# A change to a kernel

A Trainium2 kernel in raw Bass. Each change is traced through the code before it is run; then its result is given, and at the end why.

## The inputs

The reference program's inputs, by name, type and shape:

~~~text
L0_attn_x: float32 [16, 256, 128]
L0_attn_in_proj_w: float32 [772, 128]
L0_attn_conv_w: float32 [512, 4]
L0_attn_conv_b: float32 [512]
L0_attn_dt_bias: float32 [4]
L0_attn_A_log: float32 [4]
L0_attn_D: float32 [4]
L0_attn_norm_w: float32 [256]
L0_attn_out_proj_w: float32 [128, 256]
L0_attn_ln_w: float32 [128]
L0_attn_ln_b: float32 [128]
L0_ffn_w_q: float32 [128, 512]
L0_ffn_w_k: float32 [128, 512]
L0_ffn_w_gate: float32 [128, 64]
L0_ffn_value_experts: float32 [8, 8, 128, 64]
L0_ffn_output_experts: float32 [8, 8, 64, 128]
L1_attn_Wq: float32 [128, 128]
L1_attn_bq: float32 [128]
L1_attn_Wk: float32 [128, 128]
L1_attn_bk: float32 [128]
L1_attn_Wv: float32 [128, 128]
L1_attn_bv: float32 [128]
L1_attn_gamma: float32 [128]
L1_attn_beta: float32 [128]
L1_ffn_phi: float32 [128, 64, 32]
L1_ffn_W: float32 [64, 128, 128]
L1_ffn_b: float32 [64, 128]
~~~

## The kernel

This version passes the check below. Parts that the changes do not touch are left out, as marked.

~~~python
# ... lines 1 to 4 stand in the diff
F32R = mybir.dt.float32r
BF16 = mybir.dt.bfloat16
I32 = mybir.dt.int32
ALU = mybir.AluOpType
ACT = mybir.ActivationFunctionType
AX = mybir.AxisListType
NB, L, D = 16, 256, 128
P = 128
C = L // P
NH, HD = 4, 64
DI = NH * HD
NCH = (DI + 2 * D) // P
TAPS = 4
EPS = 1e-5
HB, DH, NE = 8, 64, 8
HP = HB // 2
SCALE = DH ** -0.5
NEG = -3.0e38
SCB = 3
HL = 16
WL = D // HL
SHIFT = 0.21
NX, NS = 64, 32
S = NX * NS
SB = S // P
XB = P // NS
TT = NB * C
BK, BB = 4, NB // 4
RSQRT_SEED = float(0x5F3759DF)
RSQRT_STEPS = 3
RSQRT_OPS = 3 + 4 * RSQRT_STEPS
LOG1P_TERMS = 7
def wait(eng, sem, value):
    if not isinstance(value, int) or value > 0:
        eng.wait_ge(sem, value)
def newton(pool, wait_apart, done, k, source, var, scale, eps, v, h, y, t):
    wait_apart(pool, source)
    pool.tensor_scalar(v[:], var, scale, eps, ALU.mult, ALU.add).then_inc(done, 1)
    wait_apart(pool, (done, k + 1))
    pool.tensor_scalar(h[:], v[:], -0.5, None, ALU.mult).then_inc(done, 1)
    pool.tensor_scalar(y[:].bitcast(I32), v[:].bitcast(I32), -0.5, RSQRT_SEED,
                       ALU.mult, ALU.add).then_inc(done, 1)
    for s in range(RSQRT_STEPS):
        wait(pool, done, k + 3 + 4 * s)
        pool.tensor_tensor(t[:], y[:], y[:], ALU.mult).then_inc(done, 1)
# ... lines 50 to 55 left out
def build(nc, x, xT, in_wT, conv_w, conv_b, dt_bias, A_log, Dh, norm_w, out_wT, ln_w, ln_b,
          w_q, w_k, w_gate, v_exp, o_exp, WqkvT, bq, bk, bv, gamma, beta, phi, W, b_exp,
          ident, causal, neg_blocks, strict_low, upper, head_of, rot, cosT, sinT, w8,
          out):
    x3_dram = nc.dram_tensor("x3_tok", (NB * L, D), F32, kind="Internal").ap()
    x3T_dram = nc.dram_tensor("x3_T", (D, NB * L), F32, kind="Internal").ap()
    ctx = ExitStack()
    with ctx:
        x3_stored = ctx.enter_context(nc.semaphore("x3_stored"))
        token_blocks(nc, ctx, x, xT, in_wT, conv_w, conv_b, dt_bias, A_log, Dh, norm_w, out_wT, ln_w, ln_b,
                     w_q, w_k, w_gate, v_exp, o_exp, WqkvT, bq, bk, bv, gamma, beta,
                     ident, causal, neg_blocks, strict_low, upper, head_of, rot, cosT, sinT, w8,
                     x3_dram, x3T_dram, x3_stored)
        soft_experts(nc, ctx, x3_dram, x3T_dram, x3_stored, phi, W, b_exp, ident, out)
def row(ap, n):
    return ap.rearrange("(a n) -> a n", a=1).to_broadcast([P, n])
def token_blocks(nc, kept, x, xT, in_wT, conv_w, conv_b, dt_bias, A_log, Dh, norm_w, out_wT, ln_w, ln_b,
                 w_q, w_k, w_gate, v_exp, o_exp, WqkvT, bq, bk, bv, gamma, beta,
                 ident, causal, neg_blocks, strict_low, upper, head_of, rot, cosT, sinT, w8,
                 x3_dram, x3T_dram, x3_stored):
    with ExitStack() as ctx:
        def sb(name, shape, dt=F32):
            return ctx.enter_context(nc.sbuf_tensor(name, [P] + shape, dt))
        def sem(name):
            return kept.enter_context(nc.semaphore(name))
        id_f = sb("id_f", [P])
# ... lines 82 to 134 left out
        sp = sb("sp", [TT, NH])
# ... lines 136 to 138 left out
        xt_in = sb("xt_in", [2, L])
# ... lines 140 to 184 left out
        on = sb("on", [C, HB * DH])
# ... lines 186 to 211 left out
        bank = [ctx.enter_context(nc.psum_tensor(f"bk{i}", [P, C, 512], F32)) for i in (0, 2)]
        ps_v = bank
        ps_s = [bank[k // 2][:, k % 2, :] for k in range(SCB)]
        ps_o = ctx.enter_context(nc.psum_tensor("ps_o", [P, C, 512], F32))
        ps_a = ctx.enter_context(nc.psum_tensor("ps_a", [P, 512], F32))
        ps_c = ctx.enter_context(nc.psum_tensor("ps_c", [P, 512], F32))
        ready = sem("ready")
        x_all_in = sem("x_all_in")
        oe_in = sem("oe_in")
        prep = sem("prep")
        prep_act = sem("prep_act")
        dt_ps = sem("dt_ps")
        soft = sem("soft")
        soft_act = sem("soft_act")
        x_in_sem = [sem(f"x_in_sem{u}") for u in range(2)]
        names = """a_step a_xbc_ps a_cin a_conv a_th a_xbc a_z_ps a_tz a_sz a_am a_seg_ps a_lx a_mx a_xt_ps a_xd
# ... lines 228 to 232 left out
            c_x3t_ps c_x3t c_x3""".split()
        q = {n: sem(n) for n in names}
        norms = {n: {k: sem(f"{n}_{k}") for k in ("moments", "rstd", "rows")}
# ... lines 236 to 238 left out
        CONSTS = [(id_f, ident), (causal_s, causal), (negb_f, neg_blocks), (low_s, strict_low), (upp_s, upper),
# ... lines 240 to 242 left out
        ROWS = [(dtb, dt_bias, NH), (alog, A_log, NH), (d_h, Dh, NH), (lnw, ln_w, D), (lnb, ln_b, D),
                (bv_s, bv, D), (gam, gamma, D), (bet, beta, D)]
        COLS = [(bq_s, bq), (bk_s, bk)]
        READY = 16 * (len(CONSTS) + len(ROWS) + len(COLS))
        PREP = 15
        PREP_ACT = 5
        def wait_apart(eng, *waits):
            for _, v in waits:
                eng.compute_val(v)
            eng.wait_ge(ready, READY)
            for s, v in waits:
                wait(eng, s, v)
# ... lines 255 to 269 left out
        def scale_rows(dve, n, src, dst, b):
            wait(dve, norms[n]["rstd"], RSQRT_OPS * (b + 1))
            for c in range(C):
                dve.tensor_scalar(dst[:, c, :], src[:, c, :], nbuf[n][1][:, c, 0:1], rstd_of(n)[:, c:c + 1],
                                  ALU.subtract, ALU.mult).then_inc(norms[n]["rows"], 1)
        block = ctx.enter_context(nc.Block())
        @block.sync
        def _(sp):
            sp.dma_start(x_all, xT).then_inc(x_all_in, 16)
            for dst, src in CONSTS:
                sp.dma_start(dst[:], src).then_inc(ready, 16)
            for dst, src, n in ROWS:
                sp.dma_start(dst[:], row(src, n)).then_inc(ready, 16)
            for dst, src in COLS:
                sp.dma_start(dst[:], src.rearrange("(p a) -> p a", a=1)).then_inc(ready, 16)
            sp.wait_ge(dt_ps, 1)
            sp.dma_start(oe[:], o_exp).then_inc(oe_in, 16)
            def load(b, u):
                for v in (b - 1, C * (b - 1), b * L):
                    sp.compute_val(v)
# ... lines 290 to 293 left out
                sp.dma_start(xt_in[:, u, :], xT[:, bass.ds(b * L, L)]).then_inc(x_in_sem[u], 16)
                sp.dma_start(x_in[:, u, :, :], x[bass.ds(b * L, L), :].rearrange("(c p) d -> p c d", p=P)
                             ).then_inc(x_in_sem[u], 16)
            def store(b):
                for v in (b + 1, b * L):
                    sp.compute_val(v)
                sp.wait_ge(x_all_in, 16)
                wait(sp, q["c_x3"], b + 1)
                sp.dma_start(x3_dram[bass.ds(b * L, L), :].rearrange("(c p) d -> p c d", p=P), x3[:]
# ... lines 303 to 305 left out
                sp.dma_start(x3T_dram[:, bass.ds(b * L, L)], x3T[:]).then_inc(x3_stored, 16)
# ... lines 307 to 309 left out
            with sp.Fori(1, NB // 2 - 1) as pair:
                for u in range(2):
                    load(2 * pair + u + 1, 1 - u)
                    store(2 * pair + u - 2)
# ... lines 314 to 318 left out
        def _(pe):
            def mm3(ps, lh, ll, rh, rl, first=True, last=True):
                pe.matmul(ps, lh, rh, start=first, stop=False, skip_group_check=True)
                pe.matmul(ps, lh, rl, start=False, stop=False, skip_group_check=True)
                return pe.matmul(ps, ll, rh, start=False, stop=last, skip_group_check=True)
            def a_xbc(b, u, r, half):
# ... lines 325 to 329 left out
                for j in range(2):
                    ch = DI + (2 * half + j) * P
                    last = pe.matmul(ps_a[:, j * L:(j + 1) * L], in_w[:, ch:ch + P], xt_in[:, u, :],
                                     start=True, stop=True, skip_group_check=True)
                last.then_inc(q["a_xbc_ps"], 1)
            def a_z(b, u):
# ... lines 336 to 338 left out
                for c in range(C):
                    last = pe.matmul(ps_a[:, c * DI:(c + 1) * DI], xt_in[:, u, c * P:(c + 1) * P], in_w[:, 0:DI],
# ... lines 341 to 350 left out
            def a_xt(b):
                wait(pe, q["a_xbc"], b + 1)
                wait(pe, q["a_lx"], C * b + 2)
                for c in range(C):
                    for j in range(2):
                        last = pe.transpose(ps_a[:, c * DI + j * P:c * DI + (j + 1) * P],
                                            xbc[:, j, c * P:(c + 1) * P], id_f[:])
                last.then_inc(q["a_xt_ps"], 1)
            def a_bg(b):
                wait(pe, q["a_xd"], 2 * b + 2)
                pe.transpose(ps_a[:, 0:P], xbc[:, 2, 0:P], id_f[:])
# ... lines 362 to 385 left out
            def a_yt(b, more):
                wait(pe, q["a_yg"], b + 1)
                if more:
                    wait(pe, q["a_cin"], 2 * b + 4)
                for j in range(2):
                    for c in range(C):
                        last = pe.transpose(ps_a[:, j * L + c * P:j * L + (c + 1) * P],
                                            yg[:, c, j * P:(j + 1) * P], id_f[:])
# ... lines 394 to 401 left out
            def a_x1t(b, u):
                wait(pe, q["a_x1"], b + 1)
                for c in range(C):
                    last = pe.transpose(ps_a[:, c * P:(c + 1) * P], x1[:, u, c, :], id_f[:])
# ... lines 406 to 432 left out
            def b_oht(b):
                wait(pe, q["b_gate"], 7 * b + 7)
                wait(pe, q["b_x2t"], b)
                pe.transpose(ps_o[:, 1, P:2 * P], oh[:].rearrange("p c h e -> p (c h e)"), id_f[:]
# ... lines 437 to 450 left out
            def b_turn(b, h):
# ... lines 452 to 454 left out
                for k in range(3):
                    last = pe.transpose(ps_v[1][:, 1, k * P:(k + 1) * P], pr[:, h % 2, k, :], id_f[:])
# ... lines 457 to 469 left out
            def b_ot(b):
                for c in range(C):
                    wait(pe, q["b_on"], C * b + c + 1)
                    for hp in range(HP):
                        last = pe.transpose(ps_v[0][:, hp // 2, (hp % 2) * L + c * P:(hp % 2) * L + (c + 1) * P],
                                            on[:, c, hp * P:(hp + 1) * P], id_f[:])
                last.then_inc(q["b_ot_ps"], 1)
            def b_mask(b, e):
# ... lines 478 to 484 left out
                for hp in range(HP):
                    for c in range(C):
                        rows = slice(64 * c, 64 * c + 64)
                        last = pe.matmul(ps_v[k][:, c, hp * P:(hp + 1) * P],
                                         pick[rows, hp, e, :, :].rearrange("p a k -> p (a k)"), ohT[rows, :],
# ... lines 490 to 498 left out
            def b_oat(b):
                wait(pe, q["b_oa"], b + 1)
                for c in range(C):
                    last = pe.transpose(ps_o[:, 1, c * P:(c + 1) * P], oa[:, c * P:(c + 1) * P], id_f[:])
                last.then_inc(q["b_oat_ps"], 1)
            def b_x2t(b, u, more):
                wait(pe, norms["lnB"]["rows"], C * (b + 1))
                if more:
                    wait(pe, q["b_eg"], b + 2)
                for c in range(C):
                    last = pe.transpose(ps_o[:, 1, L + c * P:L + (c + 1) * P], x2[:, u, c, :], id_f[:])
# ... lines 510 to 528 left out
            def c_krt(b):
                wait(pe, q["c_qr"], 3 * b + 3)
                for c in range(C):
                    last = pe.transpose(ps_c[:, c * P:(c + 1) * P], qr[:, 1, c * P:(c + 1) * P], id_f[:])
# ... lines 533 to 548 left out
            def c_x3t(b):
                wait(pe, q["c_x3"], b + 1)
                for c in range(C):
                    last = pe.transpose(ps_c[:, c * P:(c + 1) * P], x3[:, c, :], id_f[:])
                last.then_inc(q["c_x3t_ps"], 1)
            pe.wait_ge(x_all_in, 16)
            pe.wait_ge(ready, READY)
# ... lines 556 to 564 left out
            def slot(r, u, a, b, c, more):
# ... lines 566 to 601 left out
                for h in range(HB):
# ... lines 603 to 610 left out
                    if more and h == 5:
# ... lines 612 to 620 left out
                if more:
                    a_xbc(t + 1, 1 - u, r1, 1)
                if a:
                    a_yt(t, more)
# ... lines 625 to 642 left out
            with pe.Fori(1, NB // 2 - 1) as pair:
                for u in range(2):
                    slot(pair, u, True, True, True, True)
# ... lines 646 to 650 left out
        def _(act):
            def copy(dst, src):
                return nc.scalar.activation(dst, src, ACT.Copy)
# ... lines 654 to 758 left out
            act.wait_ge(ready, READY)
# ... lines 760 to 766 left out
            def slot(r, u, a, b, c, more):
# ... lines 768 to 796 left out
                for h in range(HB):
# ... lines 798 to 803 left out
                    if more and h == 5:
# ... lines 805 to 807 left out
                if more:
# ... lines 809 to 815 left out
                if more:
# ... lines 817 to 824 left out
            with act.Fori(1, NB // 2 - 1) as pair:
                for u in range(2):
                    slot(pair, u, True, True, True, True)
# ... lines 828 to 832 left out
        def _(dve):
            V = nc.vector
            def a_steps(b):
                wait_apart(dve, (q["a_xd"], 2 * b), (q["a_bg_ps"], b), (q["a_am"], C * b))
                V.tensor_copy(dt_b[:], dt_all[:, bass.ds(b * C, C), :]).then_inc(q["a_step"], 1)
                V.tensor_copy(a_b[:], a_all[:, bass.ds(b * C, C), :]).then_inc(q["a_step"], 1)
# ... lines 839 to 906 left out
            def a_res(b, u):
# ... lines 908 to 910 left out
                V.tensor_scalar(V_r[:], V_r[:], 0.5, None, ALU.mult).then_inc(norms["rms"]["rows"], 1)
                wait(dve, norms["rms"]["rows"], b + 1)
# ... lines 913 to 919 left out
            def a_ln1(b):
                scale_rows(dve, "ln1", ra, na, b)
                wait(dve, norms["ln1"]["rows"], C * (b + 1))
# ... lines 923 to 929 left out
            def a_ln2(b, u):
                wait(dve, norms["lnB"]["rows"], C * (b - 1))
                wait(dve, norms["ln2"]["rstd"], RSQRT_OPS * (b + 1))
                for c in range(C):
                    ins = V.tensor_scalar(x1[:, u, c, :], na[:, c, :], nbuf["ln2"][1][:, c, 0:1],
                                          rstd_of("ln2")[:, c:c + 1], ALU.subtract, ALU.mult)
                ins.then_inc(q["a_x1"], 1)
            def a_x1l(b, u):
                wait(dve, q["a_x1h"], b + 1)
                V.tensor_tensor(x1L[:, u, :], ps_a[:, 0:L], x1H[:, u, :].bitcast(F32), ALU.subtract
# ... lines 940 to 1057 left out
            def c_ln(b):
                scale_rows(dve, "lnC", rc2, ncn, b)
                wait(dve, norms["lnC"]["rows"], C * (b + 1))
# ... lines 1061 to 1066 left out
            def c_x3(b):
                wait(dve, norms["lnD"]["rstd"], RSQRT_OPS * (b + 1))
                wait(dve, x3_stored, 32 * b)
                for c in range(C):
                    ins = V.tensor_scalar(x3[:, c, :], n2[:, c, :], nbuf["lnD"][1][:, c, 0:1],
                                          rstd_of("lnD")[:, c:c + 1], ALU.subtract, ALU.mult)
                ins.then_inc(q["c_x3"], 1)
            dve.wait_ge(ready, READY)
            V.tensor_copy(id_b[:], id_f[:]).then_inc(prep, 1)
# ... lines 1076 to 1083 left out
            V.tensor_tensor(idfold[:], id_f[:, 0:64], id_f[:, 64:128], ALU.add).then_inc(prep, 1)
# ... lines 1085 to 1090 left out
            for n, (lo, full, hi) in enumerate(((wqL, wq_f, wqH), (wkL, wk_f, wkH), (wgL, wg_f, wgH))):
                dve.wait_ge(prep_act, n + 1)
                V.tensor_tensor(lo[:], full[:], hi[:].bitcast(F32), ALU.subtract).then_inc(prep, 1)
            dve.wait_ge(prep_act, 4)
            V.tensor_tensor(veL[:].rearrange("p e n -> p (e n)"), ve_f[:],
                            veH[:].rearrange("p e n -> p (e n)").bitcast(F32), ALU.subtract).then_inc(prep, 1)
# ... lines 1097 to 1126 left out
            def slot(r, u, a, b, c, more):
# ... lines 1128 to 1156 left out
                for h in range(HB):
# ... lines 1158 to 1171 left out
                    if more and h == 7:
# ... lines 1173 to 1177 left out
                for e in range(NE):
# ... lines 1179 to 1182 left out
                    if more and e == 1:
# ... lines 1184 to 1186 left out
                    if more and e == 3:
# ... lines 1188 to 1192 left out
                if more:
# ... lines 1194 to 1199 left out
            with dve.Fori(1, NB // 2 - 1) as pair:
                for u in range(2):
                    slot(pair, u, True, True, True, True)
            slot(NB // 2 - 1, 0, True, True, True, True)
            slot(NB // 2 - 1, 1, True, True, True, False)
            slot(NB // 2, 0, False, True, True, False)
            slot(NB // 2, 1, False, False, True, False)
        @block.gpsimd
        def _(pool):
            G = nc.gpsimd
            def a_am(b):
                for c in range(C):
                    wait_apart(pool, (q["a_step"], 2 * (b + 1)), (q["a_seg_ps"], C * b))
                    G.affine_select(out=am[:, c, :, :], in_=a_b[:, c, :].unsqueeze(2).to_broadcast([P, NH, P]),
                                    compare_op=ALU.is_ge, fill=0.0, base=0, pattern=[[0, NH], [1, P]],
                                    channel_multiplier=-1).then_inc(q["a_am"], 1)
            def c_km(b):
                wait_apart(pool, (q["c_g"], 2 * (b + 1)), (q["c_out_ps"], b))
                G.tensor_scalar(km[:], ks[:], 1.0 / L, SHIFT, ALU.mult, ALU.add).then_inc(q["c_km"], 1)
                wait_apart(pool, (q["c_km"], 2 * b + 1))
                G.tensor_scalar(kmh[:], h16[:], km[:], None, ALU.mult).then_inc(q["c_km"], 1)
            pool.wait_ge(ready, READY)
            pool.wait_ge(prep, PREP)
            def slot(r, u, a, b, c):
                t = 2 * r + u
                if c:
                    rsqrt(pool, "lnB", t - 2, 1.0, EPS, norms["lnB"]["moments"], 2 * C)
                if a:
                    a_am(t)
                if c:
                    c_km(t - 2)
                    rsqrt(pool, "lnC", t - 2, 1.0, 1e-12, norms["lnC"]["moments"], 2 * C)
                    rsqrt(pool, "lnD", t - 2, 1.0, EPS, norms["lnD"]["moments"], 2 * C)
                if a:
                    rsqrt(pool, "rms", t, 1.0 / DI, EPS, q["a_sq"], C)
                    rsqrt(pool, "ln1", t, 1.0, EPS, norms["ln1"]["moments"], 2 * C)
                    rsqrt(pool, "ln2", t, 1.0, EPS, norms["ln2"]["moments"], 2 * C)
            slot(0, 0, True, False, False)
            slot(0, 1, True, True, False)
            with pool.Fori(1, NB // 2) as pair:
                for u in range(2):
                    slot(pair, u, True, True, True)
            slot(NB // 2, 0, False, True, True)
            slot(NB // 2, 1, False, False, True)
# ... lines 1244 to 1263 stand in the diff
    mxb = sb("d_mxb", [P])
    nH = sb("d_nH", [P], F32R)
    nL = sb("d_nL", [P], F32R)
    ex = sb("d_ex", [2, C, BK, BB, P])
    sm = sb("d_sm", [P])
    sr = sb("d_sr", [P])
    slot_s = sb("d_slot", [XB, BK, BB, NS])
    ys = sb("d_ys", [2, BK, XB, D])
    lg = ctx.enter_context(nc.psum_tensor("d_lg", [P, BK, BB, P], F32))
    sl = ctx.enter_context(nc.psum_tensor("d_sl", [P, BK, BB, P], F32))
    ready = sem("d_ready")
    late = sem("d_late")
    x_in = [sem(f"d_x_in{c}") for c in range(C)]
    id_half = sem("d_id_half")
    w_in = [sem(f"d_w_in{u}") for u in range(2)]
    names = "lg_ps part max sub_ps ex sum mult slot_ps slot ys_ps ys y".split()
    q = {n: sem("d_" + n) for n in names}
    block = ctx.enter_context(nc.Block())
    READY = 16 * 2
    @block.sync
    def _(sp):
        sp.dma_start(phf[:], phi).then_inc(ready, 16)
        for c in range(C):
            sp.dma_start(xtf[:, :, c, :], x3T_dram.rearrange("p (b c t) -> p b c t", c=C, t=P)[:, :, c, :]
                         ).then_inc(x_in[c], 16)
        sp.dma_start(id_f[:], ident).then_inc(ready, 16)
        def load(s, u):
            for v in (BK * (s - 1), s * XB):
                sp.compute_val(v)
            sp.wait_ge(ready, READY)
            wait(sp, q["ys_ps"], BK * (s - 1))
            sp.dma_start(w[:, u, :, :], W[:, bass.ds(s * XB, XB), :]).then_inc(w_in[u], 16)
        def store(s, u):
            for v in (BK * (s + 1), s * NS):
                sp.compute_val(v)
            sp.wait_ge(ready, READY)
            wait(sp, q["y"], BK * (s + 1))
            for i in range(BB):
                batches = slice(i * BK * XB * D, (i + 1) * BK * XB * D)
                sp.dma_start(y_dram[bass.ds(s * NS, NS), batches],
                             ys[i * NS:(i + 1) * NS, u, :, :, :].rearrange("n k j e -> n (k j e)")
                             ).then_inc(y_stored[u], 16)
        load(0, 0)
# ... lines 1307 to 1312 stand in the diff
                store(2 * pair + u - 2, u)
        for u in range(2):
            store(SB - 2 + u, u)
        for u in range(2):
            sp.wait_ge(y_stored[u], 16 * BB * (SB // 2))
    @block.tensor
    def _(pe):
        def logits(s, c):
            g = C * s + c
            cols = bass.ds(s * P, P)
            for k in range(BK):
                wait(pe, q["ex"], BK * (g - 1) + k + 1 if not isinstance(g, int) or g else 0)
                for i in range(BB):
                    b = BK * i + k
                    last = pe.matmul(lg[:, k, i, :], xtf[:, b, c, :], phf[:, cols], start=(i == 0), stop=False,
                                     skip_group_check=True)
                last.then_inc(q["lg_ps"], 1)
        def subtract(s, c):
            wait(pe, q["max"], 3 * (C * s + c) + 3)
            for k in range(BK):
                pe.matmul(lg[:, k, :, :], id_r[:], nH[:].unsqueeze(1).to_broadcast([P, BB, P]), start=False,
                          stop=False, skip_group_check=True)
                pe.matmul(lg[:, k, :, :], id_r[:], nL[:].unsqueeze(1).to_broadcast([P, BB, P]), start=False,
                          stop=True, skip_group_check=True).then_inc(q["sub_ps"], 1)
        def slots(s, u, c, ks):
            wait(pe, q["mult"], C * s + c + 1)
            for k in ks:
                if c == 0:
                    wait(pe, q["ys"], BK * (s - 1) + k + 1 if not isinstance(s, int) or s else 0)
                for i in range(BB):
                    last = pe.matmul(sl[:, k, i, :], xs[:, (BK * i + k) * C + c, :], ex[:, u, c, k, i, :],
                                     start=(c == 0 and i == 0), stop=(c == C - 1), skip_group_check=True)
                last.then_inc(q["slot_ps"], 1)
        def experts(s, u, r, ks):
            wait(pe, w_in[u], 16 * (r + 1))
            for k in ks:
                wait(pe, q["slot"], BK * s + k + 1)
                for j in range(XB):
                    last = pe.matmul(sl[:, k, j, :], slot_s[:, j, k, :, :], w[:, u, j, :], start=(j == 0), stop=True,
                                     skip_group_check=True)
                last.then_inc(q["ys_ps"], 1)
        def block_of(r, u):
            s = 2 * r + u
            known = isinstance(s, int)
# ... lines 1357 to 1360 left out
            subtract(s, 0)
# ... lines 1362 to 1365 left out
            if known and s == 0:
                pe.wait_ge(x_in[1], 16)
            logits(s, 1)
            if not known or s >= 1:
                slots(s - 1, 1 - u, 0, (2, 3))
            subtract(s, 1)
            if not known or s >= 1:
                slots(s - 1, 1 - u, 1, (0, 1))
        pe.wait_ge(ready, READY)
        pe.wait_ge(id_half, 1)
        pe.wait_ge(x_in[0], 16)
        block_of(0, 0)
        pe.wait_ge(late, 32)
        block_of(0, 1)
        with pe.Fori(1, SB // 2) as pair:
            for u in range(2):
                block_of(pair, u)
        r = SB // 2 - 1
        experts(SB - 2, 0, r, (0, 1))
        slots(SB - 2, 0, 1, (2, 3))
        experts(SB - 2, 0, r, (2, 3))
        slots(SB - 1, 1, 0, range(BK))
        slots(SB - 1, 1, 1, range(BK))
        experts(SB - 1, 1, r, range(BK))
    @block.scalar
    def _(act):
        def exps(s, u, c):
            g = C * s + c
            for k in range(BK):
                wait(act, q["sub_ps"], BK * g + k + 1)
                if k == 0:
                    wait(act, q["slot_ps"], BK * (g - 3) if not isinstance(s, int) or s >= 2 else 0)
                nc.scalar.activation(ex[:, u, c, k, :, :], lg[:, k, :, :], ACT.Exp).then_inc(q["ex"], 1)
        def slots(s, ks):
            for k in ks:
                wait(act, q["slot_ps"], BK * (C * s + 1) + k + 1)
                wait(act, q["ys_ps"], BK * (s - 1) + k + 1 if not isinstance(s, int) or s else 0)
                nc.scalar.activation(slot_s[:, :, k, :, :], sl[:, k, :, :].rearrange("p b (j n) -> p j b n", j=XB),
                                     ACT.Copy).then_inc(q["slot"], 1)
        def outputs(s, u, r, ks):
            for k in ks:
                wait(act, q["ys_ps"], BK * s + k + 1)
                if k == 0:
                    wait(act, y_stored[u], 16 * BB * r)
# ... lines 1410 to 1415 stand in the diff
            if not known or s >= 2:
                outputs(s - 2, u, r - 1, (0, 1))
                slots(s - 2, (2, 3))
            exps(s, u, 0)
            if not known or s >= 2:
                outputs(s - 2, u, r - 1, (2, 3))
            exps(s, u, 1)
            if not known or s >= 1:
                slots(s - 1, (0, 1))
        for r in range(2):
            for u in range(2):
                block_of(r, u)
        with act.Fori(2, SB // 2) as pair:
            for u in range(2):
                block_of(pair, u)
        r = SB // 2 - 1
        outputs(SB - 2, 0, r, (0, 1))
        slots(SB - 2, (2, 3))
        outputs(SB - 2, 0, r, (2, 3))
        slots(SB - 1, range(BK))
        outputs(SB - 1, 1, r, range(BK))
    @block.vector
    def _(dve):
        V = nc.vector
        def greatest(g):
            for k in range(BK):
                wait(dve, q["lg_ps"], BK * g + k + 1)
                if k == 0:
                    wait(dve, q["max"], 3 * g)
                V.tensor_reduce(mp[:, k, :], lg[:, k, :, :].rearrange("p b s -> p s b"), AX.X, ALU.max
                                ).then_inc(q["part"], 1)
            wait(dve, q["part"], BK * (g + 1))
            V.tensor_reduce(mxb[:], mp[:].rearrange("p k s -> p s k"), AX.X, ALU.max).then_inc(q["max"], 1)
            wait(dve, q["max"], 3 * g + 1)
            wait(dve, q["sub_ps"], BK * g)
            V.tensor_scalar(nH[:], mxb[:], -1.0, None, ALU.mult).then_inc(q["max"], 1)
            wait(dve, q["max"], 3 * g + 2)
            V.scalar_tensor_tensor(nL[:], mxb[:], -1.0, nH[:].bitcast(F32), ALU.mult, ALU.subtract
                                   ).then_inc(q["max"], 1)
        def scaled(g, u, c):
            wait(dve, q["ex"], BK * (g + 1))
            wait(dve, q["mult"], g)
            V.tensor_reduce(sm[:], ex[:, u, c, :, :, :].rearrange("p k b s -> p s (k b)"), AX.X, ALU.add
                            ).then_inc(q["sum"], 1)
            wait(dve, q["sum"], 2 * g + 1)
            V.reciprocal(sr[:], sm[:]).then_inc(q["sum"], 1)
            wait(dve, q["sum"], 2 * g + 2)
            e = ex[:, u, c, :, :, :].rearrange("p k b s -> p (k b) s")
            V.tensor_tensor(e, e, sr[:].unsqueeze(1).to_broadcast([P, NB, P]), ALU.mult).then_inc(q["mult"], 1)
        def block_of(s, u):
            greatest(C * s)
            if not isinstance(s, int) or s:
# ... lines 1468 to 1473 stand in the diff
            for u in range(2):
                block_of(2 * pair + u, u)
        scaled(C * SB - 1, 1, 1)
    @block.gpsimd
    def _(pool):
        def bias(s, u):
            for k in range(BK):
                pool.compute_val(BK * s + k + 1)
            pool.compute_val(s * XB * D)
            for k in range(BK):
                pool.wait_ge(late, 32)
                wait(pool, q["ys"], BK * s + k + 1)
                y = ys[:, u, k, :, :].rearrange("p j e -> p (j e)")
                pool.tensor_tensor(y, y, bx[:, bass.ds(s * XB * D, XB * D)], ALU.add).then_inc(q["y"], 1)
        pool.wait_ge(late, 32)
        bias(0, 0)
        bias(1, 1)
# ... lines 1491 to 1506 stand in the diff
    yb = sb("e_yb", [2, SB, D])
    mxt = sb("e_mxt", [1])
    nmx = sb("e_nmx", [1])
    pr = sb("e_pr", [2, SB, P])
    prT = sb("e_prT", [SB, P])
    rs = sb("e_rs", [2])
    rr = sb("e_rr", [2])
    rx = sb("e_rx", [C, D])
    stt = sb("e_st", [C, 6])
    mv = sb("e_mv", [C, 2])
    v, h, y, t = (sb(f"e_n{k}", [C]) for k in range(4))
    xo = sb("e_xo", [2, C, D])
# ... lines 1519 to 1558 stand in the diff
        load(0, 0)
# ... lines 1560 to 1565 stand in the diff
            store(NB - 2 + u, u)
        for u in range(2):
            sp.wait_ge(stored[u], 16 * (NB // 2))
    @block.tensor
    def _(pe):
        def logits(b, u, c):
            n = C * b + c
            wait(pe, q["xl"], b + 1)
            wait(pe, q["pr"], n)
            cols = slice(c * P, (c + 1) * P)
            for k in range(4):
                part = slice(k * 512, (k + 1) * 512)
                pe.matmul(lg[:, k, :], xtH[:, u, cols], phH[:, part], start=True, stop=False, skip_group_check=True)
                pe.matmul(lg[:, k, :], xtH[:, u, cols], phL[:, part], start=False, stop=False,
                          skip_group_check=True)
                last = pe.matmul(lg[:, k, :], xtL[:, u, cols], phH[:, part], start=False, stop=True,
                                 skip_group_check=True)
            last.then_inc(q["lg_ps"], 1)
        def weigh(n, u, c):
            wait(pe, q["pr"], n + 1)
            for k in range(4):
                if k < 3:
                    wait(pe, q["tp"], 4 * (n - 1) + k + 2 if k < 2 else 4 * n)
                else:
                    wait(pe, q["tp"], 4 * n + 1)
                for j in range(4):
                    last = pe.transpose(tp[k % 3][:, j * P:(j + 1) * P], pr[:, c, 4 * k + j, :], id_f[:])
                last.then_inc(q["tp_ps"], 1)
            wait(pe, q["res"], n)
            for k in range(4):
                wait(pe, q["tp"], 4 * n + k + 1)
                for j in range(4):
                    s = 4 * k + j
# ... lines 1599 to 1607 stand in the diff
            if not first:
                weigh(C * b - 1, 1 - u, 1)
            logits(b, u, 1)
            pe.wait_ge(b_in[u], LOADS * (r + 1))
            weigh(C * b, u, 0)
        batch(0, 0, True)
        batch(0, 1)
        with pe.Fori(1, NB // 2) as pair:
            for u in range(2):
                batch(pair, u)
        weigh(TT - 1, 1, 1)
# ... lines 1619 to 1625 stand in the diff
            wait(act, q["max"], 2 * (n + 1))
            wait(act, q["tp_ps"], 4 * (n - 1))
            wait(act, q["inv"], n - 1)
            nc.scalar.activation(pr[:, c, :, :].rearrange("p a s -> p (a s)"), lg[:].rearrange("p a s -> p (a s)"),
                                 ACT.Exp, bias=nmx[:], accum_out=rs[:, c:c + 1]).then_inc(q["pr"], 1)
        def turned(n, ks):
            for k in ks:
                wait(act, q["tp_ps"], 4 * n + k + 1)
# ... lines 1634 to 1654 stand in the diff
        V = nc.vector
        def split(b, u):
            wait(dve, q["xh"], b + 1)
            wait(dve, q["lg_ps"], C * (b - 1))
            V.tensor_tensor(xtL[:, u, :], xtf[:, u, :], xtH[:, u, :].bitcast(F32), ALU.subtract
                            ).then_inc(q["xl"], 1)
        def greatest(n):
            wait(dve, q["lg_ps"], n + 1)
            wait(dve, q["max"], 2 * n)
            V.tensor_reduce(mxt[:], lg[:].rearrange("p a s -> p (a s)"), AX.X, ALU.max).then_inc(q["max"], 1)
            wait(dve, q["max"], 2 * n + 1)
            wait(dve, q["pr"], n)
            V.tensor_scalar(nmx[:], mxt[:], -1.0, None, ALU.mult).then_inc(q["max"], 1)
        def residual(n, u, c):
            wait(dve, q["pr"], n + 1)
            V.reciprocal(rr[:, c:c + 1], rs[:, c:c + 1]).then_inc(q["inv"], 1)
            wait(dve, q["inv"], n + 1)
            wait(dve, q["out_ps"], n + 1)
            V.scalar_tensor_tensor(rx[:, c, :], po[:, 0:D], rr[:, c:c + 1], xs[:, u, c, :], ALU.mult, ALU.add
                                   ).then_inc(q["res"], 1)
            wait(dve, q["res"], n + 1)
            V.bn_stats(stt[:, c, :], rx[:, c, :]).then_inc(q["moments"], 1)
            wait_apart(dve, (q["moments"], 2 * n + 1))
            V.bn_aggr(mv[:, c, :], stt[:, c, :]).then_inc(q["moments"], 1)
        def norm(b, u, r):
            wait(dve, q["rstd"], RSQRT_OPS * (b + 1))
            wait(dve, stored[u], 16 * r)
# ... lines 1682 to 1709 stand in the diff
        batch(0)
        batch(1)
        with pool.Fori(1, NB // 2) as pair:
            for u in range(2):
                batch(2 * pair + u)
def constants():
    import numpy as np
    f = np.float32
    i = np.arange(P)
    ident = np.eye(P, dtype=f)
    causal = (i[:, None] <= i[None, :]).astype(f)
    neg = np.zeros((P, 3, P), f)
    later = i[None, :] > i[:, None]
    neg[:, 0][later] = NEG
    neg[:, 2][later] = NEG
    strict = (i[:, None] > i[None, :]).astype(f)
    head_of = (i[:, None] // WL == i[None, :] // WL).astype(f)
    rot = np.zeros((P, P), f)
    rot[i[1::2], i[0::2]] = -1.0
    rot[i[0::2], i[1::2]] = 1.0
    inv = (f(1.0) / np.power(f(10000.0), np.arange(0, D, 2, dtype=f) / f(D))).astype(f)
    ang = (np.arange(L, dtype=f)[:, None] * inv).astype(f)
    cosT = np.repeat(np.cos(ang.astype(np.float64)).astype(f).T, 2, axis=0)
    sinT = np.repeat(np.sin(ang.astype(np.float64)).astype(f).T, 2, axis=0)
    w8 = np.broadcast_to(np.arange(NE, 0, -1).astype(f), (P, NE))
    return dict(ident=ident, causal=causal, neg_blocks=neg, strict_low=strict, upper=causal, head_of=head_of,
                rot=rot, cosT=cosT, sinT=sinT, w8=w8)
def layout(d):
    import numpy as np
    x = np.asarray(d["L0_attn_x"]).reshape(NB * L, D)
    wq, wk, wv = (np.asarray(d[f"L1_attn_W{n}"]).T for n in "qkv")
    a = dict(
        x=x, xT=x.T, in_wT=np.asarray(d["L0_attn_in_proj_w"]).T,
        conv_w=np.asarray(d["L0_attn_conv_w"]).reshape(NCH, P, TAPS).transpose(1, 0, 2),
        conv_b=np.asarray(d["L0_attn_conv_b"]).reshape(NCH, P).T,
        dt_bias=d["L0_attn_dt_bias"], A_log=d["L0_attn_A_log"], Dh=d["L0_attn_D"],
        norm_w=np.asarray(d["L0_attn_norm_w"]).reshape(2, P).T,
        out_wT=np.asarray(d["L0_attn_out_proj_w"]).T.reshape(2, P, D).transpose(1, 0, 2),
        ln_w=d["L0_attn_ln_w"], ln_b=d["L0_attn_ln_b"],
        w_q=d["L0_ffn_w_q"], w_k=d["L0_ffn_w_k"], w_gate=d["L0_ffn_w_gate"],
        v_exp=np.asarray(d["L0_ffn_value_experts"]).transpose(2, 0, 1, 3).reshape(D, NE * HB * DH),
        o_exp=np.asarray(d["L0_ffn_output_experts"]).reshape(NE, HP, 2, DH, D).transpose(2, 3, 1, 0, 4)
        .reshape(P, HP, NE, D),
        WqkvT=np.concatenate([wq, wk, wv], axis=1),
        bq=d["L1_attn_bq"], bk=d["L1_attn_bk"], bv=d["L1_attn_bv"],
        gamma=d["L1_attn_gamma"], beta=d["L1_attn_beta"],
        phi=np.asarray(d["L1_ffn_phi"]).reshape(D, S),
        W=np.asarray(d["L1_ffn_W"]).transpose(1, 0, 2), b_exp=np.asarray(d["L1_ffn_b"]).reshape(-1),
# ... lines 1758 to 1760 left out
def kernel(**inputs):
    import numpy as np
    import concourse.bacc as bacc
    from concourse.bass_utils import run_bass_kernel_spmd
    nc = bacc.Bacc("TRN2", target_bir_lowering=False, num_devices=1)
    arrays = layout(inputs)
    aps = {k: nc.dram_tensor(k, v.shape, mybir.dt.from_np(v.dtype), kind="ExternalInput").ap()
# ... lines 1768 to 1772 left out
~~~

## The check

Each version is built for the chip and then run in the instruction-level simulator with its race detector on. The run must end, and the outputs must be finite and agree with the reference within bounds. A version can fail by a data race, a semaphore race, a deadlock, NaN or inf, wrong values, a read of memory that it has not written, or a refusal by the build. The simulator fills memory that was never written with NaN and refuses most reads of bytes that still belong to an earlier tile.

## Change 1, to the kernel above

~~~diff
--- before.py
+++ after.py
@@ -1,4 +1,5 @@
 from contextlib import ExitStack
+from types import SimpleNamespace
 import concourse.bass as bass
 from concourse import mybir
 F32 = mybir.dt.float32
@@ -1244,20 +1245,25 @@
 def soft_experts(nc, kept, x3_dram, x3T_dram, x3_stored, phi, W, b_exp, ident, out):
     y_dram = nc.dram_tensor("y_slots", (SB * NS, NB * XB * D), F32, kind="Internal").ap()
     y_stored = [kept.enter_context(nc.semaphore(f"y_stored{u}")) for u in range(2)]
-    with ExitStack() as ctx:
-        dispatch(nc, ctx, kept, x3_dram, x3T_dram, phi, W, b_exp, ident, y_dram, y_stored)
-    with ExitStack() as ctx:
-        combine(nc, ctx, kept, x3_dram, x3T_dram, phi, ident, y_dram, out)
-def dispatch(nc, ctx, kept, x3_dram, x3T_dram, phi, W, b_exp, ident, y_dram, y_stored):
+    with ExitStack() as outer:
+        def sb(name, shape, dt=F32):
+            return outer.enter_context(nc.sbuf_tensor(name, [P] + shape, dt))
+        shared = SimpleNamespace(id_f=sb("d_id", [P]), phf=sb("d_phf", [S]), phH=sb("d_phH", [S], F32R),
+                                 phL=sb("d_phL", [S], F32R), xtf=sb("e_xtf", [2, L]),
+                                 xt_in=[kept.enter_context(nc.semaphore(f"e_xt_in{u}")) for u in range(2)])
+        with ExitStack() as ctx:
+            dispatch(nc, ctx, kept, shared, x3_dram, x3T_dram, phi, W, b_exp, ident, y_dram, y_stored)
+        with ExitStack() as ctx:
+            combine(nc, ctx, kept, shared, x3_dram, x3T_dram, y_dram, out)
+def dispatch(nc, ctx, kept, shared, x3_dram, x3T_dram, phi, W, b_exp, ident, y_dram, y_stored):
     def sb(name, shape, dt=F32):
         return ctx.enter_context(nc.sbuf_tensor(name, [P] + shape, dt))
     def sem(name):
         return kept.enter_context(nc.semaphore(name))
-    id_f = sb("d_id", [P])
+    id_f, phf = shared.id_f, shared.phf
     id_r = sb("d_idr", [P], F32R)
     xtf = sb("d_xtf", [NB, C, P])
     xs = sb("d_xs", [TT, D])
-    phf = sb("d_phf", [S])
     w = sb("d_w", [2, XB, D])
     bx = sb("d_bx", [SB * XB * D])
     mp = sb("d_mp", [BK, P])
@@ -1307,6 +1313,8 @@
         load(1, 1)
         sp.dma_start(xs[:], x3_dram.rearrange("(n p) d -> p n d", p=P)).then_inc(late, 16)
         sp.dma_start(bx[:], row(b_exp, S * D // NS)).then_inc(late, 16)
+        for u in range(2):
+            sp.dma_start(shared.xtf[:, u, :], x3T_dram[:, u * L:(u + 1) * L]).then_inc(shared.xt_in[u], 16)
         with sp.Fori(1, SB // 2) as pair:
             for u in range(2):
                 load(2 * pair + u, u)
@@ -1410,6 +1418,7 @@
                 nc.scalar.activation(ys[:, u, k, :, :], sl[:, k, :, :], ACT.Copy).then_inc(q["ys"], 1)
         act.wait_ge(ready, READY)
         nc.scalar.activation(id_r[:], id_f[:], ACT.Copy).then_inc(id_half, 1)
+        nc.scalar.activation(shared.phH[:], phf[:], ACT.Copy).then_inc(id_half, 1)
         def block_of(r, u):
             s = 2 * r + u
             known = isinstance(s, int)
@@ -1468,6 +1477,8 @@
                 scaled(C * s - 1, 1 - u, 1)
             greatest(C * s + 1)
             scaled(C * s, u, 0)
+        dve.wait_ge(id_half, 2)
+        V.tensor_tensor(shared.phL[:], phf[:], shared.phH[:].bitcast(F32), ALU.subtract).then_inc(id_half, 1)
         block_of(0, 0)
         block_of(1, 1)
         with dve.Fori(1, SB // 2) as pair:
@@ -1491,16 +1502,12 @@
         with pool.Fori(1, SB // 2) as pair:
             for u in range(2):
                 bias(2 * pair + u, u)
-def combine(nc, ctx, kept, x3_dram, x3T_dram, phi, ident, y_dram, out):
+def combine(nc, ctx, kept, shared, x3_dram, x3T_dram, y_dram, out):
     def sb(name, shape, dt=F32):
         return ctx.enter_context(nc.sbuf_tensor(name, [P] + shape, dt))
     def sem(name):
         return kept.enter_context(nc.semaphore(name))
-    id_f = sb("e_id", [P])
-    phf = sb("e_phf", [S])
-    phH = sb("e_phH", [S], F32R)
-    phL = sb("e_phL", [S], F32R)
-    xtf = sb("e_xtf", [2, L])
+    id_f, phH, phL, xtf, xt_in = shared.id_f, shared.phH, shared.phL, shared.xtf, shared.xt_in
     xtH = sb("e_xtH", [2, L], F32R)
     xtL = sb("e_xtL", [2, L], F32R)
     xs = sb("e_xs", [2, C, D])
@@ -1519,40 +1526,40 @@
     lg = ctx.enter_context(nc.psum_tensor("e_lg", [P, 4, 512], F32))
     tp = [ctx.enter_context(nc.psum_tensor(f"e_tp{k}", [P, 512], F32)) for k in range(3)]
     po = ctx.enter_context(nc.psum_tensor("e_po", [P, 512], F32))
-    ready = sem("e_ready")
-    halves = sem("e_halves")
-    halves_act = sem("e_halves_act")
     b_in = [sem(f"e_b_in{u}") for u in range(2)]
     stored = [sem(f"e_stored{u}") for u in range(2)]
     q = {n: sem("e_" + n) for n in "xh xl lg_ps max pr tp_ps tp out_ps inv res moments rstd rows".split()}
     block = ctx.enter_context(nc.Block())
-    READY = 32
-    LOADS = 16 * (2 + XB)
+    LOADS = 16 * (1 + XB)
     def wait_apart(eng, *waits):
         for _, value in waits:
             eng.compute_val(value)
-        eng.wait_ge(ready, READY)
+        eng.wait_ge(xt_in[0], 16)
         for s, value in waits:
             wait(eng, s, value)
     @block.sync
     def _(sp):
-        sp.dma_start(phf[:], phi).then_inc(ready, 16)
-        sp.dma_start(id_f[:], ident).then_inc(ready, 16)
+        def rows(b):
+            return x3_dram[bass.ds(b * L, L), :].rearrange("(c p) d -> p c d", p=P)
+        def load_xt(b, u):
+            for value in (C * (b - 1), b * L):
+                sp.compute_val(value)
+            sp.wait_ge(xt_in[0], 16)
+            wait(sp, q["lg_ps"], C * (b - 1))
+            sp.dma_start(xtf[:, u, :], x3T_dram[:, bass.ds(b * L, L)]).then_inc(xt_in[u], 16)
         def load(b, u):
             for value in (C * (b - 1), b * L) + tuple(b * (XB * D) + j * D for j in range(XB)):
                 sp.compute_val(value)
-            sp.wait_ge(ready, READY)
+            sp.wait_ge(xt_in[0], 16)
             wait(sp, q["res"], C * (b - 1))
-            sp.dma_start(xtf[:, u, :], x3T_dram[:, bass.ds(b * L, L)]).then_inc(b_in[u], 16)
-            sp.dma_start(xs[:, u, :, :], x3_dram[bass.ds(b * L, L), :].rearrange("(c p) d -> p c d", p=P)
-                         ).then_inc(b_in[u], 16)
+            sp.dma_start(xs[:, u, :, :], rows(b)).then_inc(b_in[u], 16)
             for j in range(XB):
                 y_j = y_dram.rearrange("(k n) w -> n k w", n=NS)[:, :, bass.ds(b * (XB * D) + j * D, D)]
                 sp.dma_start(yb[j * NS:(j + 1) * NS, u, :, :], y_j).then_inc(b_in[u], 16)
         def store(b, u):
             for value in (C * (b + 1), b * L):
                 sp.compute_val(value)
-            sp.wait_ge(ready, READY)
+            sp.wait_ge(xt_in[0], 16)
             wait(sp, q["rows"], C * (b + 1))
             sp.dma_start(out[bass.ds(b * L, L), :].rearrange("(c p) d -> p c d", p=P), xo[:, u, :, :]
                          ).then_inc(stored[u], 16)
@@ -1560,6 +1567,7 @@
         load(1, 1)
         with sp.Fori(1, NB // 2) as pair:
             for u in range(2):
+                load_xt(2 * pair + u, u)
                 load(2 * pair + u, u)
                 store(2 * pair + u - 2, u)
         for u in range(2):
@@ -1599,9 +1607,6 @@
                     last = pe.matmul(po[:, 0:D], prT[:, s, :], yb[:, u, s, :], start=(s == 0), stop=(s == SB - 1),
                                      skip_group_check=True)
             last.then_inc(q["out_ps"], 1)
-        pe.wait_ge(ready, READY)
-        pe.wait_ge(halves, 1)
-        pe.wait_ge(halves_act, 1)
         def batch(r, u, first=False):
             b = 2 * r + u
             logits(b, u, 0)
@@ -1619,7 +1624,7 @@
     @block.scalar
     def _(act):
         def split(b, u, r):
-            wait(act, b_in[u], LOADS * (r + 1))
+            wait(act, xt_in[u], 16 * (r + 1))
             wait(act, q["lg_ps"], C * (b - 1))
             nc.scalar.activation(xtH[:, u, :], xtf[:, u, :], ACT.Copy).then_inc(q["xh"], 1)
         def exps(n, c):
@@ -1634,21 +1639,23 @@
                 wait(act, q["out_ps"], n)
                 nc.scalar.activation(prT[:, 4 * k:4 * k + 4, :].rearrange("p a s -> p (a s)"), tp[k % 3][:],
                                      ACT.Copy).then_inc(q["tp"], 1)
-        act.wait_ge(ready, READY)
-        nc.scalar.activation(phH[:], phf[:], ACT.Copy).then_inc(halves_act, 1)
-        def batch(r, u, first=False):
+        def batch(r, u, first=False, more=True):
             b = 2 * r + u
-            split(b, u, r)
             if not first:
                 turned(C * b - 1, range(4))
             exps(C * b, 0)
+            if more:
+                split(b + 1, 1 - u, r + u)
             turned(C * b, range(4))
             exps(C * b + 1, 1)
+        split(0, 0, 0)
         batch(0, 0, True)
         batch(0, 1)
-        with act.Fori(1, NB // 2) as pair:
+        with act.Fori(1, NB // 2 - 1) as pair:
             for u in range(2):
                 batch(pair, u)
+        batch(NB // 2 - 1, 0)
+        batch(NB // 2 - 1, 1, more=False)
         turned(TT - 1, range(4))
     @block.vector
     def _(dve):
@@ -1682,28 +1689,30 @@
             for c in range(C):
                 V.tensor_scalar(xo[:, u, c, :], rx[:, c, :], mv[:, c, 0:1], y[:, c:c + 1], ALU.subtract, ALU.mult
                                 ).then_inc(q["rows"], 1)
-        dve.wait_ge(halves_act, 1)
-        V.tensor_tensor(phL[:], phf[:], phH[:].bitcast(F32), ALU.subtract).then_inc(halves, 1)
-        def batch(r, u, first=False):
+        def batch(r, u, first=False, more=True):
             b = 2 * r + u
-            split(b, u)
             greatest(C * b)
+            if more:
+                split(b + 1, 1 - u)
             if not first:
                 residual(C * b - 1, 1 - u, 1)
             greatest(C * b + 1)
             if not first:
                 norm(b - 1, 1 - u, r if u else r - 1)
             residual(C * b, u, 0)
+        split(0, 0)
         batch(0, 0, True)
         batch(0, 1)
-        with dve.Fori(1, NB // 2) as pair:
+        with dve.Fori(1, NB // 2 - 1) as pair:
             for u in range(2):
                 batch(pair, u)
+        batch(NB // 2 - 1, 0)
+        batch(NB // 2 - 1, 1, more=False)
         residual(TT - 1, 1, 1)
         norm(NB - 1, 1, NB // 2 - 1)
     @block.gpsimd
     def _(pool):
-        pool.wait_ge(ready, READY)
+        pool.wait_ge(xt_in[0], 16)
         def batch(b):
             newton(pool, wait_apart, q["rstd"], RSQRT_OPS * b, (q["moments"], 2 * C * (b + 1)),
                    mv[:, :, 1], 1.0, EPS, v, h, y, t)
~~~

### Trace

1. Hunks in order.
 - Import of SimpleNamespace.
 - soft_experts: an outer stack owns d_id, d_phf, d_phH, d_phL, e_xtf and the two semaphores xt_in.
 - dispatch takes id_f and phf from it.
 - Dispatch SP: two DMAs into e_xtf, each adding 16 to xt_in[u].
 - Dispatch ACT: phH copy on id_half. Dispatch DVE: waits id_half 2, writes phL, increments id_half.
 - combine: own copies and e_ready, halves, halves_act are gone; LOADS falls to 16 * (1 + XB); wait_apart waits on xt_in[0].
 - Combine SP: load_xt split out of load. PE: three waits removed.
 - Combine ACT and DVE: split moved one batch ahead, loops shortened, tails unrolled. Pool: start wait replaced.

2. Space, with SB = 16, XB = 4, BB = 4. Dispatch held id 0.5 KiB, id_r 0.5, xtf 16, xs 16, phf 8, w 4, bx 32, mp 2, mxb/nH/nL 1.5, ex 32, sm/sr 1, slot_s 8, ys 16: 137.5 KiB. The addition is phH 8, phL 8 and e_xtf 2, giving 155.5 KiB, far below the roughly 208 KiB usable. Combine keeps only one extra buffer set already counted there. Two semaphores replace three.

3. Does id_half still mean id_r for PE? ACT issues `id_r` then `phH`, both adding one, after `act.wait_ge(ready, READY)`. ACT is strict FIFO, so value 1 is id_r. DVE raises it to 3 only after `dve.wait_ge(id_half, 2)`. PE waits for 1, which only the first increment supplies first. No cycle arises: ACT's two copies need only the input DMAs.

4. phL reads phf and phH on DVE. The wait for 2 covers phH, and phf through ACT's ready wait. The operands are SBUF, one bitcast to F32, with an F32R output, the same instruction that stood in combine. phf is 2048 elements on all 128 partitions in both.

5. PE in combine lost `ready`, `halves` and `halves_act`. Who orders id_f, phH and phL? id_f landed before `pe.wait_ge(ready, READY)` in dispatch, on the same engine. phH and phL were written in the dispatch block by ACT and DVE, and are read by logits(0). Two routes exist. The first is the block end between dispatch and combine. The second is direct: logits(0) waits `q["xl"]` 1, incremented by DVE's split, which follows phL on DVE's FIFO, and xl follows xh, from ACT after phH. The second route alone already orders both operands.

6. The prefetched xtf DMAs read x3T_dram, as dispatch's x_in loads at the block start do, and lie later on SP. Completion is not assumed from the block end: `wait(act, xt_in[u], 16 * (r + 1))` guards ACT's read, and DVE's read follows xh. The buffer is in the outer stack, so no combine tensor can take its bytes while the DMA is in flight.

7. xt_in counts. split(0,0,0): 16. batch(0,0): split(1,1,0): 16 on xt_in[1]. batch(0,1): split(2,0,1): 32, supplied by load_xt(2). pair 1: u=0 gives split(3,1,1): 32; u=1 gives split(4,0,2): 48, loads 0, 2, 4. batch(7,0): split(15,1,7): 128, eight loads 1, 3 .. 15. The last batch has more=False, so there are 16 splits for 16 batches.

8. Overwrite of xtf: load_xt(b) waits lg_ps C*(b-1). For b=2 that is 2, logits n=0 and 1 done, which needed xl 1, hence both reads of xtf[:,0]. xtH/xtL for b+1 share a half with b-1; split(b+1) waits lg_ps 2b, through logits(b-1). Closed on both sides.

9. b_in now gets xs plus four yb DMAs, 80 per batch, matching LOADS = 80. The former path from b_in to DVE's xs read through split is gone. Which wait replaces it? residual waits `q["out_ps"], n + 1`; PE increments that in weigh(n), which lies after `pe.wait_ge(b_in[u], LOADS * (r + 1))`. For n=0, out_ps 1 follows b_in[0] 80; for n=1, later still. yb is read in the same weigh. xs reuse is held by res C*(b-1). Ordered.

10. Does the earlier split close a cycle? Middle trip b=6. ACT: turned(11), exps(12), split(7), turned(12), exps(13). DVE: greatest(12), split(7), residual(11), greatest(13), norm(5), residual(12). DVE's split needs xh 8, hence ACT past exps(12). exps(12) needs max 26 from greatest(12), already issued, and inv 11, whose last increment is residual(10) in DVE batch 5. residual(11) is not required. turned(11) needs weigh(11)'s transposes and out_ps 11; weigh's later half waits res 11, residual(10), also done. So ACT reaches split(7).

11. split(7) needs load_xt(7). SP's order is load_xt(6), load(6), store(4), load_xt(7). load(6) needs res 10, residual(9) in DVE batch 5; store(4) needs rows 10, norm(4), also batch 5; load_xt(7) needs lg_ps 12, logits(5). All precede greatest(12). At the start, split(2) in batch 1 needs only load_xt(2), with lg_ps 2, placed before load(2), whose res 2 comes after DVE's split(2). Putting load_xt first is what avoids a cycle here.

12. Tail: split(15) in batch 14 needs store(12), hence rows 26 from norm(12), DVE batch 13. norm(13,1,6) waits stored[1] 96, stores 1 to 11, with store(11) issued in SP's trip 13. norm(14,0,7) waits 112, stores 0 to 12, issued in trip 14. Final residual(31) and norm(15,1,7) need stored[1] 112, through store(13), issued in trip 15 once norm(13) is done. It ends.

13. xt_in[0] replaces a constant semaphore in wait_apart, while load_xt goes on raising it to 128. Can a late Pool or SP wait for 16 be met by a mixture? DMA b=2 is issued only after SP's own `wait_ge(xt_in[0], 16)` in load(0,0), so the first 16 always come from the first DMA. DMA b=4 waits lg_ps 6, which follows ACT's wait for 32. On xt_in[1], load_xt(3) waits lg_ps 4, following split(1) and its wait for 16. No two DMAs of one semaphore are in flight together, which is the hazard the Trainium skill's DMA page warns of. A detector stricter about a lagging waiter remains a small doubt.

14. Forecast: no fault follows from the printed lines. The riskiest new access is DVE's read of xs without a direct b_in wait, closed by `wait(dve, q["out_ps"], n + 1)` behind PE's b_in wait; next is the reuse of xt_in[0], closed by SP's wait for 16. The values are the same computations moved earlier, so a pass is expected.

Verdict before the run: it passes the check (chance of passing: 83 in 100).

### Result

The version passed the check.

## Why change 1 passed

A near version failed with a data race:

~~~text
RaceCondition: Single-core race (core 0)
WRITE(e_rr) without proper synchronization with prior op WRITE(e_rr) that updates e_ready to 16, but this WRITE only waited on e_ready >= 0. The prior op is SDMA packets on HWDGE queue of SP (qSPDynamicHW) engines 0 (#184 on engine 0).
Prior Instruction I-8644 :  SP DMACopy out=[dt.float32@e_rr_set:[[2, 1], [1, 1]]] in=[dt.float32@x3_tok_set:[[1, 1], [1, 1]]] queue=qSPDynamicHW mode=Copy oob_is_err=True cce_op=AluOpType.bypass single_packet=False ant_dge_precooked=True  update:S[e_ready]+=16
[cut]
~~~

From that version to this one:

~~~diff
--- before.py
+++ after.py
@@ -1527,15 +1527,13 @@
     tp = [ctx.enter_context(nc.psum_tensor(f"e_tp{k}", [P, 512], F32)) for k in range(3)]
     po = ctx.enter_context(nc.psum_tensor("e_po", [P, 512], F32))
-    ready = sem("e_ready")
     b_in = [sem(f"e_b_in{u}") for u in range(2)]
     stored = [sem(f"e_stored{u}") for u in range(2)]
     q = {n: sem("e_" + n) for n in "xh xl lg_ps max pr tp_ps tp out_ps inv res moments rstd rows".split()}
     block = ctx.enter_context(nc.Block())
-    READY = 16
     LOADS = 16 * (1 + XB)
     def wait_apart(eng, *waits):
         for _, value in waits:
             eng.compute_val(value)
-        eng.wait_ge(ready, READY)
+        eng.wait_ge(xt_in[0], 16)
         for s, value in waits:
             wait(eng, s, value)
@@ -1544,9 +1542,8 @@
         def rows(b):
             return x3_dram[bass.ds(b * L, L), :].rearrange("(c p) d -> p c d", p=P)
-        sp.dma_start(rr[0:1, 0:1], x3_dram[0:1, 0:1]).then_inc(ready, 16)
         def load_xt(b, u):
             for value in (C * (b - 1), b * L):
                 sp.compute_val(value)
-            sp.wait_ge(ready, READY)
+            sp.wait_ge(xt_in[0], 16)
             wait(sp, q["lg_ps"], C * (b - 1))
             sp.dma_start(xtf[:, u, :], x3T_dram[:, bass.ds(b * L, L)]).then_inc(xt_in[u], 16)
@@ -1554,5 +1551,5 @@
             for value in (C * (b - 1), b * L) + tuple(b * (XB * D) + j * D for j in range(XB)):
                 sp.compute_val(value)
-            sp.wait_ge(ready, READY)
+            sp.wait_ge(xt_in[0], 16)
             wait(sp, q["res"], C * (b - 1))
             sp.dma_start(xs[:, u, :, :], rows(b)).then_inc(b_in[u], 16)
@@ -1563,5 +1560,5 @@
             for value in (C * (b + 1), b * L):
                 sp.compute_val(value)
-            sp.wait_ge(ready, READY)
+            sp.wait_ge(xt_in[0], 16)
             wait(sp, q["rows"], C * (b + 1))
             sp.dma_start(out[bass.ds(b * L, L), :].rearrange("(c p) d -> p c d", p=P), xo[:, u, :, :]
@@ -1716,5 +1713,5 @@
     @block.gpsimd
     def _(pool):
-        pool.wait_ge(ready, READY)
+        pool.wait_ge(xt_in[0], 16)
         def batch(b):
             newton(pool, wait_apart, q["rstd"], RSQRT_OPS * b, (q["moments"], 2 * C * (b + 1)),
~~~

The easiest break was in dropping the start waits in combine. DVE and PE no longer wait on any `ready`, so every buffer filled by DMA needs another chain to its first user. `xtf` has one: `wait(act, xt_in[u], 16 * (r + 1))`, then `xh`, `xl`, `lg_ps`. `xs` has `pe.wait_ge(b_in[u], LOADS * (r + 1))`, then `wait(dve, q["out_ps"], n + 1)`. `phH`, `phL` and `id_f` were filled in dispatch.

The near version had a DMA outside these chains: `sp.dma_start(rr[0:1, 0:1], x3_dram[0:1, 0:1]).then_inc(ready, 16)`. It only gave SP, Pool and `wait_apart` a semaphore to wait on. The message names that DMA's write to `e_rr` and a second write that "only waited on e_ready >= 0". The second is likely DVE's first `V.reciprocal(rr[:, c:c + 1], ...)`, which stands before DVE's first `wait_apart` and waits only on `pr`.

Here the DMA is gone and `eng.wait_ge(xt_in[0], 16)` uses a transfer that is needed anyway. Its first 16 cannot be a mixture, because SP waits for it in `load(0, 0)` before issuing the next DMA on that semaphore. The deciding rule is in the message: a DMA write needs proper synchronization before another write of those bytes.

On a chip. No chip run of this version is shown, and a pass in the simulator leaves that open.

The trace in hindsight. The forecast was right. Steps 9 and 13 carry it: `xs` is ordered through `out_ps`, and `xt_in[0]` is safe as the replacement. Step 11 closes the deadlock risk, and its counts hold for b = 6 and b = 7.
Step 12 is false in "Final residual(31) and norm(15,1,7) need stored[1] 112": `residual` waits on `pr`, `inv`, `out_ps`, `res` and, through `wait_apart`, on `xt_in[0]` for 16 and `moments`, never on `stored`; the 112 belongs to `norm`. The conclusion stands.
Step 1 is false in that the outer stack owns the two semaphores `xt_in`: they are entered with `kept.enter_context`, and only the five buffers are in `outer`. Nothing later depends on it.
Step 5's first route rests on the end of a block ordering engines, which no printed line shows; step 5's second route does not need it.
The pass settles, for the simulator, step 13's doubt about a lagging waiter.

To carry over. When start waits on a shared semaphore are removed or moved to another one, list each buffer that a DMA still fills and follow a chain of waits from its completion to the first read or write by each engine, a dummy DMA's target included.
